# A change to a kernel

A Trainium2 kernel in raw Bass. Each change is traced through the code before it is run; then its result is given, and at the end why.

## The inputs

From the reference program:

~~~python
kernel_name = 'mk_audio_tower_d2_tok_audfeat256_r4_2e3963'
~~~

The reference program's inputs, by name, type and shape:

~~~text
x: float32 [128, 256, 64]
L0_tok_w: float32 [5, 1, 64]
L0_tok_b: float32 [64]
L0_tok_gamma: float32 [64]
L0_tok_beta: float32 [64]
L0_tok_alpha: float32 [64]
L0_attn_W: float32 [64, 64]
L0_ffn_Wq_pk: float32 [64, 512]
L0_ffn_pk_keys: float32 [2, 64, 8, 32]
L0_ffn_Wq: float32 [64, 512]
L0_ffn_keys_table: float32 [32768, 64]
L0_ffn_values_table: float32 [32768, 64]
L0_ffn_Wo: float32 [512, 64]
L1_attn_Wqkv: float32 [64, 192]
L1_attn_Wout: float32 [64, 64]
L1_attn_bout: float32 [64]
L1_attn_gamma: float32 [64]
L1_attn_beta: float32 [64]
L1_ffn_gamma: float32 [64]
L1_ffn_beta: float32 [64]
L1_ffn_Wr: float32 [64, 8]
L1_ffn_br: float32 [8]
L1_ffn_W1: float32 [8, 64, 128]
L1_ffn_b1: float32 [8, 128]
L1_ffn_W2: float32 [8, 128, 64]
L1_ffn_b2: float32 [8, 64]
~~~

## The kernel

This version passes the check below. Parts that the changes do not touch are left out, as marked.

~~~python
from contextlib import ExitStack
import concourse.bass as bass
from concourse import mybir
F32 = mybir.dt.float32
BF16 = mybir.dt.bfloat16
U32 = mybir.dt.uint32
I32 = mybir.dt.int32
ALU = mybir.AluOpType
ACT = mybir.ActivationFunctionType
AX = mybir.AxisListType
B, T_IN, C = 128, 256, 64
TAPS, STRIDE = 5, 2
T = T_IN // STRIDE
PAD_LOW = ((T - 1) * STRIDE + TAPS - T_IN) // 2
HEADS, SIDES, SUBKEYS, DKEY = 8, 2, 64, 32
GROUPS = SIDES * HEADS
TOPK = 16
KV = 2 * C
E, HID = 8, 128
L1_HEADS = 8
NEG = -3.0e38
GATHERED = HEADS - 1
DENSE = HEADS - 1
CHUNKS = SUBKEYS * SUBKEYS // 128
# ... lines 25 to 28 left out
SEGMENTS = []
# ... lines 30 to 34 left out
CAND = _off
# ... lines 36 to 44 left out
def build(nc, x, rows, w_mask_src, wqpk_t, keys_t, wq, table, wo, wqkv, wout, wr, w1, b1_t, w2, dense_t, out):
# ... lines 46 to 48 left out
    def sem(name):
        return ctx.enter_context(nc.semaphore(name))
# ... lines 51 to 53 left out
    ident = sb("ident", [128, 128])
# ... lines 55 to 61 left out
    dense_sb = sb("dense_sb", [128, CHUNKS, KV])
    rank_val = sb("rank_val", [T, SIDES, TOPK], BF16)
    iota_e = sb("iota_e", [T, E])
    table_base = sb("table_base", [T, HEADS])
# ... lines 66 to 100 left out
    top = sb("top", [T, SIDES, HEADS, TOPK])
    top_i = sb("top_i", [T, SIDES, HEADS, TOPK], U32)
    top_f = sb("top_f", [T, SIDES, HEADS, TOPK])
    sim_rest = sb("sim_rest", [T, GROUPS, SUBKEYS])
    cand = sb("cand", [T, HEADS, CAND])
    cand_rest = sb("cand_rest", [T, HEADS, CAND])
    cand_i = sb("cand_i", [T, HEADS, CAND])
    fin = sb("fin", [T, HEADS, TOPK])
    pos_i = sb("pos_i", [T, HEADS, TOPK], U32)
    pos_f = sb("pos_f", [T, HEADS, TOPK])
# ... lines 111 to 116 stand in the diff
    dense_mov = sb("dense_mov", [128, 4, T], BF16)
    dense_inv = [sb(f"dense_inv{p}", [T, 1]) for p in range(2)]
    idx_f = sb("idx_f", [T, HEADS, TOPK])
    idx = [sb(f"idx{p}", [T, HEADS * TOPK], I32) for p in range(2)]
    fin_d = sb("fin_d", [T, HEADS, TOPK])
    fin_e = sb("fin_e", [T, HEADS, TOPK])
    fin_s = sb("fin_s", [T, HEADS])
    fin_r = sb("fin_r", [T, HEADS])
    kv_w = [sb(f"kv_w{p}", [T, HEADS, TOPK]) for p in range(2)]
    gath = [sb(f"gath{p}", [T, GATHERED, TOPK, KV]) for p in range(2)]
    wqpk_sb = gath[1][0:DKEY, 0, 0:8, :].rearrange("d k c -> d (k c)").rearrange("d (g c) -> d g c", g=GROUPS)
    keys_sb = gath[1][0:DKEY, 1, 0:8, :].rearrange("d k c -> d (k c)").rearrange("d (g c) -> d g c", g=GROUPS)
    kv = sb("kv", [T, HEADS, KV])
    prob = sb("prob", [T, HEADS, T])
# ... lines 131 to 137 stand in the diff
    prob_t = sim_rest[:, :, :].rearrange("t g k -> t (g k)").rearrange("t (h i) -> t h i", h=HEADS)
    attn_o = attn_mem[:, 0:HEADS * C]
    attn_o_t = attn_mem[:, HEADS * C:].rearrange("d (c t) -> d c t", t=T)
    dense_e = [sim_rest[:, 4 * g:4 * g + 4, :].rearrange("p a b -> p (a b)").rearrange("p (l t) -> p l t", t=T)
               for g in range(2)]
    dense_w = [sim_rest[:, 4 * g + 8:4 * g + 12, :].rearrange("p a b -> p (a b)").rearrange("p (l t) -> p l t", t=T)
# ... lines 144 to 146 left out
    b_var = sb("b_var", [T, 1])
    b_rstd0 = sb("b_rstd0", [T, 1])
    b_log = sb("b_log", [T, 1])
# ... lines 150 to 182 left out
    p_sim = psum("p_sim", [128, 1024])
    p_back = psum("p_back", [128, 512])
    p_x = psum("p_x", [128, 1024])
    p_y = psum("p_y", [128, 1024])
# ... lines 187 to 208 left out
    sim_mm = sem("sim_mm")
    idx_ready = sem("idx_ready")
    fin_d_ready = sem("fin_d_ready")
    fin_e_ready = sem("fin_e_ready")
# ... lines 213 to 218 stand in the diff
    ranks_tr = sem("ranks_tr")
    dense_mov_ready = sem("dense_mov_ready")
# ... lines 221 to 237 left out
    b_var_ready = sem("b_var_ready")
    b_rstd_ready = sem("b_rstd_ready")
# ... lines 240 to 261 left out
    sums_free = sem("sums_free")
# ... lines 263 to 265 left out
    BUILT = 7
    POOL_CONSTS = 12
# ... lines 268 to 285 stand in the diff
    @block.sync
    def _(sp):
        for dst, src in ((row[:, :], rows), (attn_w[:, :], w_mask_src), (wqpk_sb[:, :, :], wqpk_t),
                         (keys_sb[:, :, :], keys_t), (wq_sb[:, :], wq), (wo_sb[:, :, :], wo),
                         (wqkv_sb[:, :], wqkv), (wout_sb[:, :, :], wout), (wr_sb[:, :], wr), (dense_sb[:, :, :], dense_t)):
            sp.dma_start(dst, src).then_inc(consts_loaded, 16)
# ... lines 292 to 318 left out
        for it in (B // 2 - 2, B // 2 - 1):
            for p in range(2):
                store(it, p)
        for p in range(2):
            sp.wait_ge(out_free[p], 16 * (B // 2 + 1))
    @block.gpsimd
    def _(pool):
        nc.gpsimd.memset(ident[:, :], 0.0).then_inc(pool_ones, 1)
# ... lines 327 to 335 left out
        nc.gpsimd.affine_select(out=causal[:, :], in_=causal[:, :], pattern=[[-1, T]], compare_op=ALU.is_ge,
                                fill=NEG, base=0, channel_multiplier=1).then_inc(pool_consts, 1)
# ... lines 338 to 351 left out
        nc.gpsimd.tensor_copy(ident_bf[:, :], ident[:, :]).then_inc(pool_consts, 1)
# ... lines 353 to 357 left out
        low_half = pair_sel[SUBKEYS:128, :, :].rearrange("k c (l i) -> k (c l) i", l=2)
        pool.wait_ge(pool_consts, 10)
        nc.gpsimd.affine_select(out=low_half, in_=low_half, pattern=[[-1, 2 * CHUNKS], [0, SUBKEYS]],
                                compare_op=ALU.is_equal, fill=0.0, base=0, channel_multiplier=1
                                ).then_inc(pool_consts, 1)
        pool.wait_ge(consts_loaded, 16 * N_CONST_DMAS)
# ... lines 364 to 371 stand in the diff
                        out=gath[p][:, h, k, :], out_offset=None, in_=table[:, :],
                        in_offset=bass.IndirectOffsetOnAxis(ap=idx[p][:, c:c + 1], axis=0),
                    ).then_inc(gathered[p][h], 16)
        with pool.Fori(0, B // 2) as it:
# ... lines 376 to 378 left out
    def _(dve):
        V = nc.vector
        V_sync = dve.drain
# ... lines 382 to 390 left out
        def front_var(src):
# ... lines 392 to 395 left out
            V.tensor_scalar(f_var[:, :], rowstat[:, 1:2], EPS, None, ALU.add).then_inc(f_var_ready, 1)
        def front_norm(dst, src, count, ready):
            dve.wait_ge(f_rstd_ready, count)
            newton(f_var, f_rstd0, f_tmp, f_rstd)
            normalise(dst, src, rowstat[:, 0:1], f_rstd[:, 0:1]).then_inc(ready, 1)
            V_sync()
        def back_var(src):
# ... lines 403 to 406 left out
            V.tensor_scalar(b_var[:, :], b_mv[:, 1:2], EPS, None, ALU.add).then_inc(b_var_ready, 1)
        def back_norm(dst, src, count):
            dve.wait_ge(b_rstd_ready, count)
# ... lines 410 to 413 left out
        def conv(it, p):
            dve.wait_ge(x_loaded[p], 48 * it + 48)
            V.tensor_tensor(taps[:, :, :], xwin[p][:, :, :],
                            rc("conv_w").rearrange("t (k c) -> t k c", k=TAPS), ALU.mult).then_inc(conv_done, 1)
            V_sync()
            V.tensor_reduce(y[:, :], taps[:, :, :].rearrange("t k c -> t c k"), AX.X, ALU.add)
            V_sync()
            V.tensor_tensor(y[:, :], y[:, :], rc("conv_b"), ALU.add)
            V_sync()
            V.bn_stats(stats6[:, :], y[:, :])
            V_sync()
            V.bn_aggr(rowstat[:, :], stats6[:, :]).then_inc(rowstats_ready, 1)
        def deviation(it, p):
            V_sync()
            dve.wait_ge(mean_ready, 2 * it + p + 1)
            V.tensor_copy(tok_mean[:, :], p_front[:, 0:1])
            V_sync()
            V.tensor_tensor(dev[:, :], rowstat[:, 0:1], tok_mean[:, :], ALU.subtract)
            V_sync()
            V.scalar_tensor_tensor(dev_sq[:, :], dev[:, :], dev[:, 0:1], rowstat[:, 1:2], ALU.mult,
                                   ALU.add).then_inc(dev_ready, 1)
        def variance(it, p):
            dve.wait_ge(var_ready, 2 * it + p + 1)
            V.tensor_scalar(f_var[:, :], p_front[:, 1:2], EPS_TOK, None, ALU.add).then_inc(f_var_ready, 1)
# ... lines 438 to 454 left out
        def add_attn0(it, p):
            dve.wait_ge(attn0_mm, 2 * it + p + 1)
            V.tensor_tensor(h1[p][:, :], h0[:, :], p_front[:, 384:448], ALU.add)
            V_sync()
            front_var(h1[p][:, :])
        def norm2(it, p):
            front_norm(xh2[:, :], h1[p][:, :], 3 * (2 * it + p) + 3, xh2_ready)
# ... lines 462 to 470 stand in the diff
            for g in range(GROUPS):
                V.max(tops[:, g, 0:8], sim[:, g, :])
            V_sync()
            for g in range(GROUPS):
                V.max_index(tops_i[:, g, 0:8], tops[:, g, 0:8], sim[:, g, :])
                V.match_replace(sim_rest[:, g, :], tops[:, g, 0:8], sim[:, g, :], NEG)
            V_sync()
            for g in range(GROUPS):
                V.max(tops[:, g, 8:16], sim_rest[:, g, :])
            V_sync()
# ... lines 481 to 515 stand in the diff
                V.tensor_tensor(onehot, onehot, cand_i[:, h, None, :].to_broadcast([T, TOPK, CAND]), ALU.mult)
# ... lines 517 to 526 stand in the diff
                            .to_broadcast([T, TOPK, SIDES, SUBKEYS]), ALU.is_equal)
            V_sync()
            V.tensor_scalar(chosen[:, :], cand_last[:, :], NEG, None, ALU.is_equal)
            V_sync()
            with nc.allow_low_precision(reason="counts of 16 at most"):
                for r0, n, w, off in SEGMENTS:
                    V.tensor_reduce(rank_val[:, 0, r0:r0 + n],
                                    chosen[:, off:off + n * w].rearrange("t (r c) -> t r c", r=n), AX.X, ALU.add)
            V_sync()
            V.tensor_tensor(rank_hot, rank_hot,
                            rank_val[:, :, :].rearrange("t s r -> t r s")[:, :, :, None]
                            .to_broadcast([T, TOPK, SIDES, SUBKEYS]), ALU.mult).then_inc(ranks_ready, 1)
# ... lines 539 to 544 left out
            V.tensor_tensor(kv_w[p][:, :, :], fin_e[:, :, :],
                            fin_r[:, :, None].to_broadcast([T, HEADS, TOPK]), ALU.mult).then_inc(kv_w_ready, 1)
            V_sync()
        def dense_start(it, p):
            dve.wait_ge(ranks_tr, 2 * it + p + 1)
            V.tensor_copy(dense_mov[:, 0, :], p_back[:, 128:256])
            V.tensor_copy(dense_mov[:, 1, :], p_back[:, 0:128])
            V_sync()
            V.tensor_tensor(rest, p_back[:, 0:128], dense_mov[:, 1, :], ALU.subtract)
            V_sync()
            V.tensor_copy(dense_mov[:, 2, :], rest)
            V_sync()
            V.tensor_tensor(dense_mov[:, 3, :], rest, dense_mov[:, 2, :], ALU.subtract).then_inc(dense_mov_ready, 1)
        def dense(it, p, first, end):
            for g in range(first, end):
                dve.wait_ge(dense_e_ready, GROUPS_D * (2 * it + p) + g + 1)
                V.scalar_tensor_tensor(
                    dense_w[g % 2],
                    p_sim[:, 512 * (g % 2):512 * (g % 2) + 512].rearrange("p (l d t) -> p l d t", d=2, t=T)[:, :, 0, :],
# ... lines 564 to 585 stand in the diff
                            row_inv[:, :, None].to_broadcast([T, HEADS, C]), ALU.mult).then_inc(attn_o_ready, 1)
            if ahead is not None:
                norm1(*ahead)
            dve.wait_ge(wo_mm, b + 1)
            V.tensor_tensor(h2[:, :], h1[p][:, :], p_back[:, 0:C], ALU.add)
            V_sync()
            back_var(h2[:, :])
            if following is not None:
                dense(*following, 0, 2)
            back_norm(xh3[:, :], h2[:, :], 4 * b + 1)
            dve.sem_inc(xh3_ready, 1)
            if ahead is not None:
# ... lines 598 to 603 stand in the diff
            if ahead is not None:
                norm2(*ahead)
            if following is not None:
                dense(*following, 4, 6)
# ... lines 608 to 611 left out
            V.scalar_tensor_tensor(l1_a[:, :], p_back[0:C, 128:192], k_inv[:, 0:1], block8[:, :], ALU.mult,
                                   ALU.mult).then_inc(l1_a_ready, 1)
            if following is not None:
                dense(*following, 6, 8)
            dve.wait_ge(l1_o_mm, b + 1)
            V.tensor_tensor(l1_x[:, :, :, :],
                            p_back[0:C, 256:384].rearrange("d (m j) -> d j m", j=L1_HEADS)[:, :, None, :]
                            .to_broadcast([C, L1_HEADS, L1_HEADS, T // L1_HEADS]),
                            block8[:, :].rearrange("d (h e) -> d h e", e=C // L1_HEADS)[:, None, :, 0:1]
# ... lines 621 to 633 stand in the diff
            V.tensor_tensor(z[:, :], z[:, :], rc("l1_beta"), ALU.add)
            V_sync()
            V.tensor_tensor(h3[:, :], h2[:, :], z[:, :], ALU.add)
# ... lines 637 to 645 stand in the diff
            V.tensor_tensor(xn[:, :], xn[:, :], rc("ffn_beta"), ALU.add).then_inc(xn_ready, 1)
            dve.wait_ge(logit_mm, b + 1)
            V.tensor_tensor(logit[:, :], p_back[:, 192:192 + E], rc("br"), ALU.add)
# ... lines 649 to 651 left out
            V.max_index(best_i[:, :], best[:, :], logit[:, :])
            V.tensor_tensor(gap[:, :], best[:, 1:2], best[:, 0:1], ALU.subtract).then_inc(gap_ready, 1)
# ... lines 654 to 661 left out
            V.tensor_tensor(mix[:, 1:2], mix[:, 0:1], gap_e[:, :], ALU.mult)
            V_sync()
            for j in range(2):
                V.tensor_scalar(pick[:, j, :], iota_e[:, :], best_f[:, j:j + 1], mix[:, j:j + 1],
                                ALU.is_equal, ALU.mult)
# ... lines 667 to 672 stand in the diff
            V_sync()
            V.tensor_tensor(y_e[:, :, :], y_e[:, :, :], w_full[:, :, None].to_broadcast([T, E, C]), ALU.mult)
            V_sync()
            V.tensor_reduce(y_sum[:, :], y_e[:, :, :].rearrange("t e c -> t c e"), AX.X, ALU.add)
            V_sync()
            dve.wait_ge(out_free[p], 16 * it + 16)
            V.tensor_tensor(h_out[p][:, :], h3[:, :], y_sum[:, :], ALU.add).then_inc(out_ready, 1)
            V_sync()
# ... lines 681 to 687 stand in the diff
        act.dma_start(w1_sb[:, :, :], w1).then_inc(consts_loaded, 16)
        act.dma_start(w2_sb[:, :, :], w2).then_inc(consts_loaded, 16)
        act.dma_start(b1_sb[:, :], b1_t).then_inc(consts_loaded, 16)
        A.preload_act_table_set("natural_log_exp_and_others")
        act.wait_ge(score_mm, 1)
        for c in range(2):
            last = A.copy(score_w[:, 512 * c:512 * c + 512], p_sim[0:C, 512 * c:512 * c + 512])
        last.then_inc(score_ready, 1)
        def root(var_sem, rstd_sem, count, var, log, rstd0):
            act.wait_ge(var_sem, count)
            A.activation(log[:, :], var[:, :], ACT.Ln)
            act.drain()
            A.activation(rstd0[:, :], log[:, :], ACT.Exp, scale=-0.5).then_inc(rstd_sem, 1)
        def queries(it, p):
            act.wait_ge(q_mm, 2 * it + p + 1)
            for c in range(2):
                last = A.activation(q_t[:, 4 * c:4 * c + 4, :].rearrange("d h t -> d (h t)"),
                                    p_x[0:C, 512 * c:512 * c + 512], ACT.Copy, scale=Q_SCALE)
# ... lines 706 to 717 stand in the diff
            act.wait_ge(gram_mm, 2 * it + p + 1)
            A.copy(gram[:, :], p_front[0:C, 256:320])
            A.copy(xh1_t[:, :], p_front[0:C, 128:256]).then_inc(gram_ready, 1)
        def attn_m_copy(it, p):
            act.wait_ge(attn_m_mm, 2 * it + p + 1)
            A.copy(attn_m[:, :], p_front[0:C, 320:384]).then_inc(attn_m_ready, 1)
        def xh2_copy(it, p):
            act.wait_ge(xh2_tr, 2 * it + p + 1)
            A.copy(xh2_t[p][:, :], p_front[0:C, 128:256]).then_inc(xh2_t_ready, 1)
        def tokens(it, p):
            front_root(it, p, 1)
            front_root(it, p, 2)
            gram_copies(it, p)
# ... lines 731 to 740 stand in the diff
            pass
        def dense(it, p, first, end):
            for g in range(first, end):
                act.wait_ge(pair_mm, GROUPS_D * (2 * it + p) + g + 1)
                A.activation(
                    dense_e[g % 2],
                    p_sim[:, 512 * (g % 2):512 * (g % 2) + 512].rearrange("p (l d t) -> p l d t", d=2, t=T)[:, :, 1, :],
                    ACT.Exp).then_inc(dense_e_ready, 1)
        def back(it, p, following, ahead):
            b = 2 * it + p
# ... lines 751 to 761 stand in the diff
                act.wait_ge(out_ready, b)
            for c in range(2):
                last = A.copy(k_t[:, 4 * c:4 * c + 4, :].rearrange("d h t -> d (h t)"),
# ... lines 765 to 771 left out
            if ahead is not None:
                front_root(*ahead, 1)
            act.wait_ge(prob_tr, b + 1)
            for c in range(2):
                last = A.copy(prob_t[:, 4 * c:4 * c + 4, :].rearrange("j h i -> j (h i)"),
                              p_x[:, 512 * c:512 * c + 512])
# ... lines 778 to 783 stand in the diff
                gram_copies(*ahead)
            root(b_var_ready, b_rstd_ready, 4 * b + 1, b_var, b_log, b_rstd0)
            if following is not None:
                dense(*following, 0, 2)
            if ahead is not None:
                attn_m_copy(*ahead)
            act.wait_ge(xh3_tr, b + 1)
            A.copy(xh3_t[:, :], p_back[0:C, 64:192]).then_inc(xh3_t_ready, 1)
            if ahead is not None:
# ... lines 793 to 798 stand in the diff
            A.activation(ek_t[:, :], p_back[0:C, 256:384], ACT.Exp, bias=neg_kmax[:, 0:1],
                         accum_out=k_sum[:, 0:1]).then_inc(ek_t_ready, 1)
            act.wait_ge(ek_tr, b + 1)
            A.copy(ek[:, :], p_back[:, 64:128]).then_inc(ek_ready, 1)
# ... lines 803 to 816 stand in the diff
            A.activation(gap_e[:, :], gap[:, :], ACT.Exp).then_inc(gap_e_ready, 1)
            act.wait_ge(hid_mm, b + 1)
            for e in range(E):
# ... lines 820 to 826 stand in the diff
        TR = nc.tensor.transpose
        pe.wait_ge(consts_loaded, 16 * N_CONST_DMAS)
        pe.wait_ge(pool_consts, POOL_CONSTS)
        for g in range(GROUPS):
            last = M(p_sim[0:C, SUBKEYS * g:SUBKEYS * g + SUBKEYS], wqpk_sb[:, g, :], keys_sb[:, g, :],
# ... lines 832 to 834 left out
        def queries(it, p):
            for h in range(HEADS):
                last = M(p_x[0:C, T * h:T * h + T], wq_sb[:, C * h:C * h + C], xh2_t[p][:, :],
# ... lines 838 to 849 stand in the diff
            hold(pe, rowstats_ready, 2 * it + p + 1)
            M(p_front[:, 0:1], mean_w[:, :], rowstat[:, 0:1], start=True, stop=True).then_inc(mean_ready, 1)
        def variance(it, p):
            hold(pe, dev_ready, 2 * it + p + 1)
            M(p_front[:, 1:2], mean_w[:, :], dev_sq[:, :], start=True, stop=True).then_inc(var_ready, 1)
        def gram_product(it, p):
            hold(pe, xh1_ready, 2 * it + p + 1)
            TR(p_front[0:C, 128:256], xh1[:, :], ident[:, :])
            M(p_front[0:C, 256:320], xh1[:, :], xh1[:, :], start=True, stop=True).then_inc(gram_mm, 1)
        def attn_m_product(it, p):
            hold(pe, gram_ready, 2 * it + p + 1)
            M(p_front[0:C, 320:384], attn_w[:, :], gram[:, :], start=True, stop=True).then_inc(attn_m_mm, 1)
        def attn0_product(it, p):
            hold(pe, attn_m_ready, 2 * it + p + 1)
            M(p_front[:, 384:448], xh1_t[:, :], attn_m[:, :], start=True, stop=True).then_inc(attn0_mm, 1)
        def xh2_transpose(it, p):
            hold(pe, xh2_ready, 2 * it + p + 1)
            TR(p_front[0:C, 128:256], xh2[:, :], ident[:, :]).then_inc(xh2_tr, 1)
        def scores(it, p):
            hold(pe, xh2_t_ready, 2 * it + p + 1)
            for c in range(2):
                last = M(p_sim[:, 512 * c:512 * c + 512], xh2_t[p][:, :], score_w[:, 512 * c:512 * c + 512],
                         start=True, stop=True)
            last.then_inc(sim_mm, 1)
# ... lines 874 to 883 stand in the diff
            for r in range(TOPK):
                last = M(p_back[:, 128:256], rank_hot[:, r, :, :].rearrange("t s i -> t (s i)"), ident_bf[:, :],
                         start=(r == 0), stop=(r == TOPK - 1))
            last.then_inc(ranks_tr, 1)
        def pair_sums(it, p, g):
            if g == 0:
                hold(pe, dense_mov_ready, 2 * it + p + 1)
            if g >= 2:
                hold(pe, dense_w_ready, GROUPS_D * (2 * it + p) + g - 1)
            for l in range(PER_GROUP):
                sel = pair_sel[:, PER_GROUP * g + l, :]
                at = 512 * (g % 2) + 256 * l
                M(p_sim[:, at:at + 256], sel, dense_mov[:, 0:2, :].rearrange("p a t -> p (a t)"),
                  start=True, stop=False, skip_group_check=True)
                M(p_sim[:, at + 128:at + 256], sel, dense_mov[:, 2, :], start=False, stop=False,
                  skip_group_check=True)
                last = M(p_sim[:, at + 128:at + 256], sel, dense_mov[:, 3, :], start=False, stop=True,
                         skip_group_check=True)
            last.then_inc(pair_mm, 1)
        def dense_product(it, p, g):
# ... lines 904 to 910 stand in the diff
                pair_sums(it, p, g)
                if g > first:
                    dense_product(it, p, g - 1)
            dense_product(it, p, end - 1)
        def back(it, p, following, ahead):
            b = 2 * it + p
# ... lines 917 to 937 stand in the diff
            last.then_inc(prob_tr, 1)
            hold(pe, prob_t_ready, b + 1)
            for h in range(HEADS):
                last = M(p_y[:, C * h:C * h + C], prob_t[:, h, :], kv[:, h, C:KV], start=True, stop=True)
            last.then_inc(attn_mm, 1)
            hold(pe, attn_o_ready, b + 1)
# ... lines 944 to 958 left out
            TR(p_back[0:C, 64:192], xh3[:, :], ident[:, :]).then_inc(xh3_tr, 1)
# ... lines 960 to 969 left out
            TR(p_back[:, 64:128], ek_t[:, :], ident[0:C, 0:C]).then_inc(ek_tr, 1)
# ... lines 971 to 975 left out
            M(p_back[0:C, 128:192], ek[:, :], l1_q[:, :], start=True, stop=True).then_inc(l1_a_mm, 1)
            hold(pe, l1_a_ready, b + 1)
            M(p_back[0:C, 256:384], l1_a[:, :], l1_v_t[:, :], start=True, stop=True).then_inc(l1_o_mm, 1)
            if following is not None:
                dense(*following, 6, 8)
            hold(pe, l1_x_ready, b + 1)
            for j in range(L1_HEADS):
                last = M(p_back[:, 0:C], l1_x[:, j, :, :].rearrange("d h m -> d (h m)"), wout_sb[:, j, :],
                         start=(j == 0), stop=(j == L1_HEADS - 1))
# ... lines 985 to 1004 stand in the diff
    import concourse.bacc as bacc
    from concourse.bass_utils import run_bass_kernel_spmd
    g = {k: np.asarray(v) for k, v in inputs.items()}
    spread = {"conv_w": g["L0_tok_w"], "conv_b": g["L0_tok_b"], "tok_gamma": g["L0_tok_gamma"],
              "tok_beta": g["L0_tok_beta"], "tok_alpha": g["L0_tok_alpha"], "bout": g["L1_attn_bout"],
              "l1_gamma": g["L1_attn_gamma"], "l1_beta": g["L1_attn_beta"], "ffn_gamma": g["L1_ffn_gamma"],
              "ffn_beta": g["L1_ffn_beta"], "br": g["L1_ffn_br"], "b2": g["L1_ffn_b2"]}
    rows = np.concatenate([spread[n].reshape(-1) for n in ROWS])
    arrays = {
        "x": g["x"],
        "rows": np.broadcast_to(rows[None, :], (T, ROW_WORDS)),
        "attn_w": g["L0_attn_W"],
        "wqpk_t": g["L0_ffn_Wq_pk"].reshape(C, GROUPS, DKEY).transpose(2, 1, 0),
        "keys_t": g["L0_ffn_pk_keys"].transpose(3, 0, 2, 1).reshape(DKEY, GROUPS, SUBKEYS),
# ... lines 1019 to 1037 left out
~~~

## The check

Each version is built for the chip and then run in the instruction-level simulator with its race detector on. The run must end, and the outputs must be finite and agree with the reference within bounds. A version can fail by a data race, a semaphore race, a deadlock, NaN or inf, wrong values, a read of memory that it has not written, or a refusal by the build. The simulator fills memory that was never written with NaN and refuses most reads of bytes that still belong to an earlier tile. The race detector takes semaphore waits and drains, with what follows from them, as order. Queue order serves between TensorE's matmuls and transposes, except in the row-tile case below; on another engine it does not order a compute instruction's write after an earlier compute instruction's read, whatever the distance. It also counts as data races, when nothing orders them, two engines on one PSUM bank and 32-partition quadrant, reads included; two matmuls from different row tiles of one tiling mode into one bank and quadrant; and two Pool instructions in which different Q7 cores both read or both write the same 16 partitions, the cores being counted from each operand's start partition. A wait on an engine's compute instruction covers its earlier compute instructions. Most reads of SBUF or PSUM bytes last written under another tensor's name are refused, padding included.

## Change 1, to the kernel above

~~~diff
--- before.py
+++ after.py
@@ -111,6 +111,7 @@
     onehot_mem = sb("onehot_mem", [T, TOPK * SUBKEYS])
     onehot = onehot_mem[:, 0:TOPK * CAND].rearrange("t (k c) -> t k c", k=TOPK)
     rank_hot = onehot_mem[:, :].bitcast(BF16).rearrange("t (r s i) -> t r s i", r=TOPK, s=SIDES)
+    rest = onehot_mem[:, 0:T]
     cand_last = sb("cand_last", [T, CAND])
     chosen = sb("chosen", [T, CAND])
     below = taps[:, 2:4, :]
@@ -131,7 +132,6 @@
     q_t = prob[0:C, :, :]
     attn_mem = sb("attn_mem", [T, 2 * HEADS * C])
     k_t = attn_mem[0:C, :].rearrange("d (h t) -> d h t", h=HEADS)
-    rest = attn_mem[:, HEADS * C:HEADS * C + T]
     neg_max = sb("neg_max", [T, HEADS])
     row_sum = sb("row_sum", [T, HEADS])
     row_inv = sb("row_inv", [T, HEADS])
@@ -213,6 +213,7 @@
     kv_w_ready = sem("kv_w_ready")
     gathered = [[sem(f"gathered{p}_{h}") for h in range(GATHERED)] for p in range(2)]
     scaled = sem("scaled")
+    scaled_dve = sem("scaled_dve")
     kv_mm = sem("kv_mm")
     kv_ready = sem("kv_ready")
     ranks_ready = sem("ranks_ready")
@@ -268,18 +269,25 @@
     def hold(eng, s, value):
         eng.wait_ge(s, value)
         eng.sem_inc(waits_passed, 1)
-    EARLY = 6
-    def over_batches(eng, tokens, select, dense_start, dense, back):
+    DECODED = 3
+    BY_ACT = 5
+    FIRST = 2
+    def at_sum(h):
+        slot = h if h == DENSE else h + 4 if h < 3 else h - 3
+        return slice(KV * slot, KV * slot + KV)
+    def over_batches(eng, tokens, subkeys, select, dense_start, dense, back):
         tokens(0, 0)
+        subkeys(0, 0)
         select(0, 0, None)
         dense_start(0, 0)
         dense(0, 0, 0, GROUPS_D)
         tokens(0, 1)
+        subkeys(0, 1)
+        select(0, 1, (0, 0))
         with eng.Fori(0, B // 2 - 1) as it:
             for p in range(2):
-                select(it + (p + 1) // 2, 1 - p, (it, p))
                 back(it, p, (it + (p + 1) // 2, 1 - p), (it + 1, p))
-        select(B // 2 - 1, 1, (B // 2 - 1, 0))
+                select(it + 1, p, (it + (p + 1) // 2, 1 - p))
         back(B // 2 - 1, 0, (B // 2 - 1, 1), None)
         back(B // 2 - 1, 1, None, None)
     block = ctx.enter_context(nc.Block())
@@ -364,8 +372,8 @@
         nc.gpsimd.affine_select(out=attn_w[:, :], in_=attn_w[:, :], pattern=[[1, C]], compare_op=ALU.is_gt,
                                 fill=0.0, base=0, channel_multiplier=-1).then_inc(pool_consts, 1)
         def gather(it, p):
-            hold(pool, idx_ready, 2 * it + p + 1)
             for h in range(GATHERED):
+                hold(pool, idx_ready, GATHERED * (2 * it + p) + h + 1)
                 for k in range(TOPK):
                     c = h * TOPK + k
                     nc.gpsimd.indirect_dma_start(
@@ -462,9 +470,8 @@
         def tokens(it, p):
             for step in (conv, deviation, variance, prelu, norm1, add_attn0, norm2):
                 step(it, p)
-        def select(it, p, before):
-            b = 2 * it + p
-            hold(dve, sim_mm, b + 1)
+        def subkeys(it, p):
+            hold(dve, sim_mm, 2 * it + p + 1)
             sim = p_sim[:, :].rearrange("t (g k) -> t g k", g=GROUPS)
             tops = top[:, :, :, :].rearrange("t s h k -> t (s h) k")
             tops_i = top_i[:, :, :, :].rearrange("t s h k -> t (s h) k")
@@ -481,35 +488,8 @@
             for g in range(GROUPS):
                 V.max_index(tops_i[:, g, 8:16], tops[:, g, 8:16], sim_rest[:, g, :])
             V_sync()
-            V.tensor_tensor(top_f[:, 0], top_i[:, 0], table_base[:, :, None].to_broadcast([T, HEADS, TOPK]),
-                            ALU.add)
-            V.tensor_scalar(top_f[:, 1], top_i[:, 1], float(SUBKEYS), None, ALU.mult)
-            V_sync()
-            for src, dst in ((top, cand), (top_f, cand_i)):
-                for r0, n, w, off in SEGMENTS:
-                    o = dst[:, :, off:off + n * w].rearrange("t h (r c) -> t h r c", r=n)
-                    a = src[:, 0, :, r0:r0 + n, None].to_broadcast([T, HEADS, n, w])
-                    c = src[:, 1, :, None, 0:w].to_broadcast([T, HEADS, n, w])
-                    V.tensor_tensor(o, a, c, ALU.add)
-            V_sync()
-            for h in range(HEADS):
-                V.max(fin[:, h, 0:8], cand[:, h, :])
-            V_sync()
-            for h in range(HEADS):
-                V.max_index(pos_i[:, h, 0:8], fin[:, h, 0:8], cand[:, h, :])
-                V.match_replace(cand_rest[:, h, :], fin[:, h, 0:8], cand[:, h, :], NEG)
-            V_sync()
-            for h in range(HEADS):
-                V.max(fin[:, h, 8:16], cand_rest[:, h, :])
-            V_sync()
-            for h in range(HEADS):
-                V.max_index(pos_i[:, h, 8:16], fin[:, h, 8:16], cand_rest[:, h, :])
-            V_sync()
-            V.tensor_copy(pos_f[:, :, :], pos_i[:, :, :])
-            V.tensor_tensor(fin_d[:, :, :], fin[:, :, :], fin[:, :, 0:1].to_broadcast([T, HEADS, TOPK]),
-                            ALU.subtract).then_inc(fin_d_ready, 1)
-            V_sync()
-            for h in range(GATHERED):
+        def decode(it, p, first, end):
+            for h in range(first, end):
                 V.tensor_tensor(onehot, iota_cand[:, None, :].to_broadcast([T, TOPK, CAND]),
                                 pos_f[:, h, :, None].to_broadcast([T, TOPK, CAND]), ALU.is_equal)
                 V_sync()
@@ -517,10 +497,49 @@
                 V_sync()
                 V.tensor_reduce(idx_f[:, h, :], onehot, AX.X, ALU.add)
                 V_sync()
-            V.tensor_copy(idx[p][:, 0:GATHERED * TOPK],
-                          idx_f[:, 0:GATHERED, :].rearrange("t h k -> t (h k)")).then_inc(idx_ready, 1)
+                V.tensor_copy(idx[p][:, TOPK * h:TOPK * h + TOPK], idx_f[:, h, :]).then_inc(idx_ready, 1)
+        def weigh(it, p, h):
+            dve.wait_ge(gathered[p][h], 16 * TOPK * it + 16 * TOPK)
+            V.tensor_tensor(gath[p][:, h, :, :], gath[p][:, h, :, :],
+                            kv_w[p][:, h, :, None].to_broadcast([T, TOPK, KV]), ALU.mult).then_inc(scaled_dve, 1)
+        def select(it, p, before):
+            b = 2 * it + p
+            if before is not None:
+                weigh(*before, BY_ACT)
+            V.tensor_tensor(top_f[:, 0], top_i[:, 0], table_base[:, :, None].to_broadcast([T, HEADS, TOPK]),
+                            ALU.add)
+            V.tensor_scalar(top_f[:, 1], top_i[:, 1], float(SUBKEYS), None, ALU.mult)
+            V_sync()
+            for src, dst in ((top, cand), (top_f, cand_i)):
+                for r0, n, w, off in SEGMENTS:
+                    o = dst[:, :, off:off + n * w].rearrange("t h (r c) -> t h r c", r=n)
+                    a = src[:, 0, :, r0:r0 + n, None].to_broadcast([T, HEADS, n, w])
+                    c = src[:, 1, :, None, 0:w].to_broadcast([T, HEADS, n, w])
+                    V.tensor_tensor(o, a, c, ALU.add)
+            V_sync()
+            for h in range(HEADS):
+                V.max(fin[:, h, 0:8], cand[:, h, :])
+            V_sync()
+            for h in range(HEADS):
+                V.max_index(pos_i[:, h, 0:8], fin[:, h, 0:8], cand[:, h, :])
+                V.match_replace(cand_rest[:, h, :], fin[:, h, 0:8], cand[:, h, :], NEG)
+            V_sync()
+            for h in range(HEADS):
+                V.max(fin[:, h, 8:16], cand_rest[:, h, :])
+            V_sync()
+            for h in range(HEADS):
+                V.max_index(pos_i[:, h, 8:16], fin[:, h, 8:16], cand_rest[:, h, :])
+            V_sync()
+            V.tensor_copy(pos_f[:, :, :], pos_i[:, :, :])
+            V.tensor_tensor(fin_d[:, :, :], fin[:, :, :], fin[:, :, 0:1].to_broadcast([T, HEADS, TOPK]),
+                            ALU.subtract).then_inc(fin_d_ready, 1)
+            V_sync()
+            decode(it, p, 0, GATHERED if before is None else DECODED)
+            if before is not None:
+                for h in range(BY_ACT + 1, GATHERED):
+                    weigh(*before, h)
             V.match_replace(cand_last[:, :], fin[:, DENSE, 8:16], cand_rest[:, DENSE, :], NEG)
-            V.tensor_tensor(below, sim.rearrange("t (s h) k -> t s h k", s=SIDES)[:, :, DENSE, :],
+            V.tensor_tensor(below, p_sim[:, :].rearrange("t (s h k) -> t s h k", s=SIDES, h=HEADS)[:, :, DENSE, :],
                             top[:, :, DENSE, 0:1].to_broadcast([T, SIDES, SUBKEYS]), ALU.subtract)
             V.tensor_tensor(rank_hot, iota_k[:, None, None, :].to_broadcast([T, TOPK, SIDES, SUBKEYS]),
                             top_i[:, :, DENSE, :].rearrange("t s r -> t r s")[:, :, :, None]
@@ -564,22 +583,29 @@
                     float(SUBKEYS), dense_e[g % 2], ALU.is_gt, ALU.mult).then_inc(dense_w_ready, 1)
         def back(it, p, following, ahead):
             b = 2 * it + p
+            if following is not None:
+                dense_start(*following)
+            else:
+                for h in range(BY_ACT, GATHERED):
+                    weigh(it, p, h)
+            if ahead is not None:
+                conv(*ahead)
+                deviation(*ahead)
+                variance(*ahead)
             dve.wait_ge(s_mm, b + 1)
             V.tensor_tensor(prob[:, :, :], p_y[:, :].rearrange("t (h j) -> t h j", h=HEADS),
                             causal[:, None, :].to_broadcast([T, HEADS, T]), ALU.add)
             V_sync()
             V.tensor_reduce(neg_max[:, :], prob[:, :, :], AX.X, ALU.max, negate=True).then_inc(neg_max_ready, 1)
             if following is not None:
-                dense_start(*following)
-            if ahead is not None:
-                conv(*ahead)
-                deviation(*ahead)
-                variance(*ahead)
+                decode(*following, DECODED, DECODED + 1)
             dve.wait_ge(prob_ready, b + 1)
             V.reciprocal(row_inv[:, :], row_sum[:, :])
             V_sync()
             if ahead is not None:
                 prelu(*ahead)
+            if following is not None:
+                decode(*following, DECODED + 1, DECODED + 2)
             dve.wait_ge(attn_mm, b + 1)
             V.tensor_tensor(attn_o.rearrange("t (h d) -> t h d", h=HEADS),
                             p_y[:, 0:512].rearrange("t (h d) -> t h d", h=HEADS),
@@ -598,6 +624,8 @@
                 add_attn0(*ahead)
             if following is not None:
                 dense(*following, 2, 4)
+            if following is not None:
+                decode(*following, DECODED + 2, DECODED + 3)
             dve.wait_ge(qkv_mm, b + 1)
             V.tensor_reduce(neg_kmax[:, :], p_back[0:C, 256:384], AX.X, ALU.max, negate=True
                             ).then_inc(neg_kmax_ready, 1)
@@ -621,13 +649,13 @@
                             .to_broadcast([C, L1_HEADS, L1_HEADS, T // L1_HEADS]), ALU.mult
                             ).then_inc(l1_x_ready, 1)
             if following is not None:
-                dense(*following, 8, 12)
+                decode(*following, DECODED + 3, DECODED + 4)
             dve.wait_ge(l1_mm, b + 1)
             V.tensor_tensor(z[:, :], p_back[:, 0:C], rc("bout"), ALU.add)
             V_sync()
             back_var(z[:, :])
             if following is not None:
-                dense(*following, 12, 14)
+                dense(*following, 8, 12)
             back_norm(z[:, :], z[:, :], 4 * b + 2)
             V.tensor_tensor(z[:, :], z[:, :], rc("l1_gamma"), ALU.mult)
             V_sync()
@@ -637,9 +665,11 @@
             V_sync()
             back_var(h3[:, :])
             if following is not None:
-                dense(*following, 14, 16)
+                dense(*following, 12, 14)
             back_norm(xn[:, :], h3[:, :], 4 * b + 3)
             back_var(xn[:, :])
+            if following is not None:
+                dense(*following, 14, 16)
             back_norm(xn[:, :], xn[:, :], 4 * b + 4)
             V.tensor_tensor(xn[:, :], xn[:, :], rc("ffn_gamma"), ALU.mult)
             V_sync()
@@ -667,6 +697,8 @@
             V_sync()
             V.tensor_tensor(w_full[:, :], pick[:, 0, :], pick[:, 1, :], ALU.add)
             V_sync()
+            if ahead is not None:
+                subkeys(*ahead)
             dve.wait_ge(y_mm, b + 1)
             V.tensor_tensor(y_e[:, :, :], p_y[:, 0:512].rearrange("t (e c) -> t e c", e=E),
                             rc("b2").rearrange("t (e c) -> t e c", e=E), ALU.add).then_inc(sums_free, 1)
@@ -681,7 +713,7 @@
         dve.sem_inc(sums_free, 1)
         dve.wait_ge(consts_loaded, 16 * N_CONST_DMAS)
         dve.wait_ge(pool_consts, POOL_CONSTS)
-        over_batches(dve, tokens, select, dense_start, dense, back)
+        over_batches(dve, tokens, subkeys, select, dense_start, dense, back)
     @block.scalar
     def _(act):
         A = nc.scalar
@@ -706,12 +738,16 @@
             last.then_inc(q_ready, 1)
         def weigh(it, p, first, end):
             act.wait_ge(kv_w_ready, 2 * it + p + 1)
-            for h in range(first, end):
-                act.wait_ge(gathered[p][h], 16 * TOPK * it + 16 * TOPK)
-                for k in range(TOPK):
+            half = TOPK // 2
+            for at in range(int(2 * first), int(2 * end)):
+                h = at // 2
+                if at % 2 == 0:
+                    act.wait_ge(gathered[p][h], 16 * TOPK * it + 16 * TOPK)
+                for k in range(at % 2 * half, at % 2 * half + half):
                     last = A.activation(gath[p][:, h, k, :], gath[p][:, h, k, :], ACT.Copy,
                                         scale=kv_w[p][:, h, k:k + 1])
-                last.then_inc(scaled, 1)
+                if at % 2 == 1:
+                    last.then_inc(scaled, 1)
         def front_root(it, p, nth):
             root(f_var_ready, f_rstd_ready, 3 * (2 * it + p) + nth, f_var, f_log, f_rstd0)
         def gram_copies(it, p):
@@ -731,10 +767,12 @@
             attn_m_copy(it, p)
             front_root(it, p, 3)
             xh2_copy(it, p)
+        def subkeys(it, p):
+            pass
         def select(it, p, before):
             if before is not None:
                 queries(*before)
-                weigh(*before, 0, EARLY)
+                weigh(*before, 0 if isinstance(it, int) else FIRST, BY_ACT)
             act.wait_ge(fin_d_ready, 2 * it + p + 1)
             A.activation(fin_e[:, :, :], fin_d[:, :, :], ACT.Exp).then_inc(fin_e_ready, 1)
         def dense_start(it, p):
@@ -751,11 +789,11 @@
             last_batch = isinstance(b, int) and b == B - 1
             if last_batch:
                 queries(it, p)
-            weigh(it, p, 0 if last_batch else EARLY, GATHERED)
+                weigh(it, p, FIRST, BY_ACT)
             act.wait_ge(kv_mm, GATHERED * b + GATHERED)
-            A.copy(kv[:, 0:4, :].rearrange("t h d -> t (h d)"), p_y[:, 0:512])
-            A.copy(kv[:, 4:GATHERED, :].rearrange("t h d -> t (h d)"), p_y[:, 512:KV * GATHERED])
-            A.activation(kv[:, DENSE, :], p_y[:, KV * DENSE:KV * HEADS], ACT.Copy,
+            A.copy(kv[:, 3:GATHERED, :].rearrange("t h d -> t (h d)"), p_y[:, 0:512])
+            A.copy(kv[:, 0:3, :].rearrange("t h d -> t (h d)"), p_y[:, 512:KV * GATHERED])
+            A.activation(kv[:, DENSE, :], p_y[:, at_sum(DENSE)], ACT.Copy,
                          scale=dense_inv[p][:, 0:1]).then_inc(kv_ready, 1)
             act.wait_ge(k_tr, b + 1)
             if last_batch:
@@ -778,6 +816,8 @@
             last.then_inc(prob_t_ready, 1)
             if ahead is not None:
                 front_root(*ahead, 2)
+            if following is not None:
+                weigh(*following, 0, 1)
             act.wait_ge(attn_o_tr, b + 1)
             A.copy(attn_o_t[:, :, :].rearrange("d c t -> d (c t)"), p_y[:, 512:1024]).then_inc(attn_o_t_ready, 1)
             if ahead is not None:
@@ -793,6 +833,7 @@
                 front_root(*ahead, 3)
             if following is not None:
                 dense(*following, 2, 4)
+                weigh(*following, 1, 1.5)
             act.wait_ge(neg_kmax_ready, b + 1)
             A.activation(l1_q[:, :], p_back[:, 192:256], ACT.Copy, scale=Q_SCALE)
             A.copy(l1_v_t[:, :], p_back[0:C, 384:512])
@@ -803,14 +844,18 @@
             if ahead is not None:
                 xh2_copy(*ahead)
             if following is not None:
-                dense(*following, 4, 12)
+                dense(*following, 4, 6)
+                weigh(*following, 1.5, FIRST)
+                dense(*following, 6, 8)
             root(b_var_ready, b_rstd_ready, 4 * b + 2, b_var, b_log, b_rstd0)
             if following is not None:
+                dense(*following, 8, 12)
+            root(b_var_ready, b_rstd_ready, 4 * b + 3, b_var, b_log, b_rstd0)
+            if following is not None:
                 dense(*following, 12, 14)
-            root(b_var_ready, b_rstd_ready, 4 * b + 3, b_var, b_log, b_rstd0)
+            root(b_var_ready, b_rstd_ready, 4 * b + 4, b_var, b_log, b_rstd0)
             if following is not None:
                 dense(*following, 14, 16)
-            root(b_var_ready, b_rstd_ready, 4 * b + 4, b_var, b_log, b_rstd0)
             act.wait_ge(xn_tr, b + 1)
             A.copy(xn_t[:, :], p_back[0:C, 64:192]).then_inc(xn_t_ready, 1)
             act.wait_ge(gap_ready, b + 1)
@@ -820,7 +865,7 @@
                 last = A.activation(hid[:, e, :], p_x[:, HID * e:HID * e + HID], ACT.Gelu, bias=b1_sb[:, e:e + 1])
             last.then_inc(hid_ready, 1)
             A.preload_act_table_set("natural_log_exp_and_others")
-        over_batches(act, tokens, select, dense_start, dense, back)
+        over_batches(act, tokens, subkeys, select, dense_start, dense, back)
     @block.tensor
     def _(pe):
         M = nc.tensor.matmul
@@ -838,12 +883,16 @@
                          start=True, stop=True)
             last.then_inc(q_mm, 1)
         def sum_rows(it, p, first, end):
-            if first == 0:
-                hold(pe, sums_free, 2 * it + p + 1)
+            b = 2 * it + p
             for h in range(first, end):
-                hold(pe, scaled, GATHERED * (2 * it + p) + h + 1)
+                if h == FIRST:
+                    hold(pe, sums_free, b + 1)
+                if h < BY_ACT:
+                    hold(pe, scaled, BY_ACT * b + h + 1)
+                else:
+                    hold(pe, scaled_dve, (GATHERED - BY_ACT) * b + h - BY_ACT + 1)
                 for k in range(TOPK):
-                    last = M(p_y[:, KV * h:KV * h + KV], ident[:, :], gath[p][:, h, k, :],
+                    last = M(p_y[:, at_sum(h)], ident[:, :], gath[p][:, h, k, :],
                              start=(k == 0), stop=(k == TOPK - 1))
                 last.then_inc(kv_mm, 1)
         def mean(it, p):
@@ -874,10 +923,12 @@
         def tokens(it, p):
             for step in (mean, variance, gram_product, attn_m_product, attn0_product, xh2_transpose, scores):
                 step(it, p)
+        def subkeys(it, p):
+            pass
         def select(it, p, before):
             if before is not None:
                 queries(*before)
-                sum_rows(*before, 0, EARLY)
+                sum_rows(*before, 0 if isinstance(it, int) else FIRST, BY_ACT)
         def dense_start(it, p):
             hold(pe, ranks_ready, 2 * it + p + 1)
             TR(p_back[:, 0:128], below.rearrange("t s i -> t (s i)"), ident[:, :])
@@ -904,7 +955,7 @@
             hold(pe, dense_w_ready, GROUPS_D * (2 * it + p) + g + 1)
             for l in range(PER_GROUP):
                 c = PER_GROUP * g + l
-                M(p_y[:, KV * DENSE:KV * HEADS], dense_w[g % 2][:, l, :], dense_sb[:, c, :],
+                M(p_y[:, at_sum(DENSE)], dense_w[g % 2][:, l, :], dense_sb[:, c, :],
                   start=(c == 0), stop=(c == CHUNKS - 1))
         def dense(it, p, first, end):
             for g in range(first, end):
@@ -917,21 +968,21 @@
             last_batch = isinstance(b, int) and b == B - 1
             if last_batch:
                 queries(it, p)
-            sum_rows(it, p, 0 if last_batch else EARLY, GATHERED)
+            sum_rows(it, p, FIRST if last_batch else BY_ACT, GATHERED)
+            if following is not None:
+                dense_start(*following)
             hold(pe, kv_ready, b + 1)
             for h in range(HEADS):
                 last = TR(p_x[0:C, T * h:T * h + T], kv[:, h, 0:C], ident[:, :])
             last.then_inc(k_tr, 1)
+            if ahead is not None:
+                mean(*ahead)
+                variance(*ahead)
             hold(pe, q_ready, b + 1)
             hold(pe, k_t_ready, b + 1)
             for h in range(HEADS):
                 last = M(p_y[:, T * h:T * h + T], q_t[:, h, :], k_t[:, h, :], start=True, stop=True)
             last.then_inc(s_mm, 1)
-            if following is not None:
-                dense_start(*following)
-            if ahead is not None:
-                mean(*ahead)
-                variance(*ahead)
             hold(pe, prob_ready, b + 1)
             for h in range(HEADS):
                 last = TR(p_x[:, T * h:T * h + T], prob[:, h, :], ident[:, :])
@@ -985,20 +1036,24 @@
             last.then_inc(l1_mm, 1)
             if following is not None:
                 dense(*following, 8, 16)
-            if ahead is not None:
-                scores(*ahead)
             hold(pe, xn_ready, b + 1)
             TR(p_back[0:C, 64:192], xn[:, :], ident[:, :]).then_inc(xn_tr, 1)
             hold(pe, xn_t_ready, b + 1)
             M(p_back[:, 192:192 + E], xn_t[:, :], wr_sb[:, :], start=True, stop=True).then_inc(logit_mm, 1)
+            if ahead is not None:
+                scores(*ahead)
             for e in range(E):
                 last = M(p_x[:, HID * e:HID * e + HID], w1_sb[:, e, :], xn_t[:, :], start=True, stop=True)
             last.then_inc(hid_mm, 1)
+            if following is not None:
+                sum_rows(*following, 0, 1)
             hold(pe, hid_ready, b + 1)
             for e in range(E):
                 last = M(p_y[:, C * e:C * e + C], hid[:, e, :], w2_sb[:, e, :], start=True, stop=True)
             last.then_inc(y_mm, 1)
-        over_batches(pe, tokens, select, dense_start, dense, back)
+            if following is not None:
+                sum_rows(*following, 1, FIRST)
+        over_batches(pe, tokens, subkeys, select, dense_start, dense, back)
     ctx.close()
 def kernel(**inputs):
     import numpy as np
~~~

### Trace

1. Hunks in order.
- `rest` moves from `attn_mem` to `onehot_mem[:, 0:T]`.
- New semaphore `scaled_dve`.
- New constants DECODED=3, BY_ACT=5, FIRST=2, and `at_sum`, which permutes `p_y` slots. `over_batches` now runs `back` and then `select` two batches on, with a separate `subkeys`.
- Pool waits for `idx_ready` per head.
- DVE: `subkeys` and `decode` are split off from `select`, and `weigh` is new. `back` runs `dense_start` and `conv` first, spreads `decode` over the batch, shifts the `dense` pieces and calls `subkeys(*ahead)` near its end.
- ACT: half-head `weigh`, permuted kv copies, shifted roots and dense pieces.
- PE: `sum_rows` is split at 0, 1, 2, 5 and 7. `dense_start`, `mean` and `scores` move.

2. Schedule. The prologue does `select(0,0,None)` and then `select(0,1,(0,0))`. At it=0, p=0: back b=0, following (0,1), ahead (1,0); then select(1,0) with before (0,1). At p=1: back b=1, following (1,0), ahead (1,1); then select(1,1) with before (1,0). A middle trip, it=30: back 60, select 62 with before 61, back 61, select 63 with before 62. At it=62, p=1 the last select is 127 with before 126. Then come back 126 (following 127) and back 127. Every batch is selected once.

3. Are all indices decoded? Batch 0 decodes 0..6. Every other batch decodes 0..2 in `select` and then 3, 4, 5, 6 in the preceding batch's `back`, giving 7 increments. Pool waits for `GATHERED * (2 * it + p) + h + 1`: batch 1 head 0 is 8, batch 127 head 6 is 896. The counts match.

4. ACT weighing. In `back(b)`, `weigh(*following, 0, 1)` covers at=0,1; `(1, 1.5)` covers at=2; `(1.5, FIRST)` covers at=3 and increments. `select` covers at=4..9. That is five `scaled` increments a batch. Batch 0 gets 0..5 in one go because its `it` is an int. Batch 127 gets heads 0 and 1 in back 126 and 2..4 in its own back. PE waits for `BY_ACT * b + h + 1`, in the same order. DVE does heads 5 and 6 and PE waits for 2b+1 and 2b+2; batch 127's two are done at the top of its `back`. These agree too.

5. Can a weigh wait for ever? ACT in `back(b)` needs heads 0 and 1 of b+1, whose indices came from `select(b+1)`. DVE's wait at the top of `select` needs head 5 of `before`, decoded in the back just finished. Pool depends only on `idx_ready`. Neither wait blocks its own supply.

6. Reuse of `gath[p]` and `idx[p]`. The first write for b+2 is in `select(b+2)`, after `back(b)`, where DVE passed `s_mm`. PE issued that after all `sum_rows(b)`, which held on ACT's and DVE's scaling, itself behind `gathered`. The DMA reads of `idx` and the PE reads of `gath` are thus ordered. The constants in `gath[1]` are read by PE before `sim_mm`, so batch 1 is safe.

7. `rest` in `onehot_mem`. Its bytes overlap `rank_hot`. DVE writes it after `dve.wait_ge(ranks_tr, ...)`, when PE has finished reading. Its last read has no drain right behind it; does `decode` overwrite it as an unordered write after read? With `ahead`, conv contains `V_sync()`; without it, the prob add is followed by `V_sync()` before decode. Both paths drain. The tensor name is the same throughout, so no foreign-name read arises.

8. `below` is `taps[:, 2:4]`. `conv(*ahead)` writes taps after `dense_start`, hence after `ranks_tr`, which follows PE's transpose of `below`. The early position of `dense_start` closes this.

9. Waiting cycle at the top of `back`. DVE: ranks_tr, mean_ready, var_ready, s_mm. PE: sum_rows, dense_start, kv_ready, k_tr, mean, variance, q_ready, k_t_ready, s_mm. ACT: kv_mm, kv_ready, k_tr, k_t. ACT's kv copy needs only sum_rows, and its k_t copy only k_tr, which precedes PE's mean, and in the last batch also `out_ready` for the batch before. DVE feeds mean without needing s_mm. No cycle. ACT's `front_root(*ahead, 1)` finds `f_var_ready` already raised.

10. `p_y`. Heads 3..6 take slots 0..3; heads 0..2 take 4..6; dense keeps 7. ACT copies `kv[:, 3:GATHERED]` from 0:512 and `kv[:, 0:3]` from 512:896, which is right. The early head 0 writes cols 512:640 with start=True, which by the Trainium skill (PSUM page) clears the whole bank's written-bits but not its data. Would this break the dense accumulation in 896:1024? Its last product is in `dense(*following, 8, 16)`, issued earlier, so nothing accumulates afterwards. y uses 0:512 only.

11. Bank conflicts on `p_y`. While PE writes head 1 in the upper bank, DVE reads y from the lower bank. ACT's earlier read of 512:1024 was waited for through `attn_o_t_ready` (PE's hold stands in left-out lines). The first lower-bank sum is head 3, behind `hold(pe, sums_free, b + 1)` at head 2. The initial increment plus one per back gives b+1 exactly. Batch 127 starts at head 2, so it has the hold also.

12. `p_sim` and `sim_rest`. `scores(*ahead)` follows dense_product 15, held on `dense_w_ready`; ACT's and DVE's reads are finished. DVE's `subkeys` waits for `sim_mm`, covering PE's reads of dense_w and prob_t before it overwrites `sim_rest`. The later `below` read of `p_sim` precedes `ranks_ready`, and PE's next pair_sums come after that. `top` and `top_i` are last read in the previous select and drained.

13. Shifted dense against roots. DVE: var 4b+2, dense 8..11, norm 2, var 4b+3, dense 12..13, norm 3, var 4b+4, dense 14..15, norm 4. ACT: root 2, dense 8..11, root 3, dense 12..13, root 4, dense 14..15. The orders mesh. PE's dense(8,16) then completes before xn_ready. `b_rstd0` is rewritten only after DVE's norm has read it, since the next var comes later.

14. `p_back` and `p_x`. dense_start's writes follow ranks_ready, later than DVE's logit read. DVE's reads of it finish before `attn_o_ready`, ahead of PE's next `p_back` write. Queries write `p_x` after hid_ready; k_tr overwrites it after kv_ready, behind ACT's q_t copy. `q_t` lies on prob, as `hid` does, whose PE reads end at y_mm; PE issues the queries after that, and ACT writes `q_t` after its wait for q_mm.

15. `k_t` and `attn_mem`. PE's reads of attn_o_t for b-1 precede kv_mm(b); DVE no longer writes `rest` there. `kv` is overwritten after kv_mm(b), later than attn_mm(b-1).

16. Operands. DVE weigh reads two SBUF tensors both starting at partition 0. `idx` and `idx_f[:, h, :]` are both [T,16]. No SBUF is added, one semaphore is. The SP loop is left out; its waits see conv earlier within the same batch order.

17. Weighing: no fault was found. The riskiest new access is `rest` over `rank_hot`, closed by `dve.wait_ge(ranks_tr, 2 * it + p + 1)`; next is the early sum into the dense bank, closed by PE order. The forecast is a pass, with residual doubt over the left-out lines.

Verdict before the run: it passes the check (chance of passing: 85 in 100).

### Result

The version passed the check.

## Why change 1 passed

A near version failed with a data race:

~~~text
RaceCondition: Single-core race (core 0)
WRITE(idx0) without proper synchronization with prior op READ(idx0) that updates gathered0_0 to 272, but this WRITE only waited on gathered0_0 >= 256.
Prior Instruction I-201 :  PL DMACopy out=[dt.float32@gath0_set:[[14336, 128], [1, 128]]] in=[dt.float32@in_table_set:[[128, 32768], [1, 128]], dt.int32@idx0_set:[[128, 128], [1, 1]], R[Pool_last_index_199]] queue=qPoolDynamic mode=Copy oob_is_err=True cce_op=AluOpType.bypass single_packet=False ant_dge_precooked=False  update:S[gathered0_0]+=16
[cut]
~~~

From that version to this one (the hunks that bear on the fault; 18 others are left out):

~~~diff
--- before.py
+++ after.py
@@ -607,6 +613,4 @@
             if ahead is not None:
                 norm1(*ahead)
-            if following is not None:
-                decode(*following, DECODED + 2, DECODED + 3)
             dve.wait_ge(wo_mm, b + 1)
             V.tensor_tensor(h2[:, :], h1[p][:, :], p_back[:, 0:C], ALU.add)
@@ -622,5 +626,5 @@
                 dense(*following, 2, 4)
             if following is not None:
-                decode(*following, DECODED + 3, DECODED + 4)
+                decode(*following, DECODED + 2, DECODED + 3)
             dve.wait_ge(qkv_mm, b + 1)
             V.tensor_reduce(neg_kmax[:, :], p_back[0:C, 256:384], AX.X, ALU.max, negate=True
@@ -638,6 +642,4 @@
             if following is not None:
                 dense(*following, 6, 8)
-            if following is not None:
-                decode(*following, DECODED + 4, DECODED + 5)
             dve.wait_ge(l1_o_mm, b + 1)
             V.tensor_tensor(l1_x[:, :, :, :],
@@ -648,5 +650,5 @@
                             ).then_inc(l1_x_ready, 1)
             if following is not None:
-                dense(*following, 8, 12)
+                decode(*following, DECODED + 3, DECODED + 4)
             dve.wait_ge(l1_mm, b + 1)
             V.tensor_tensor(z[:, :], p_back[:, 0:C], rc("bout"), ALU.add)
~~~

`idx_ready` is where this could most easily have broken. Pool gathers head `h` of batch b once the count reaches `GATHERED * (2 * it + p) + h + 1`, so each batch must raise it exactly 7 times. Batch 0 decodes all seven in `select`. For every later batch `select` decodes heads 0, 1 and 2, and `back` then decodes 3, 4, 5 and 6, ending with `decode(*following, DECODED + 3, DECODED + 4)`.

The near version also had `decode(*following, DECODED + 4, DECODED + 5)`. With `DECODED = 3` that is head 7, the dense head, and one increment too many. After batches 0 and 1 its count is 7 + 8 = 15, which is exactly Pool's threshold for head 0 of batch 2 (7 × 2 + 0 + 1). The gather can therefore read `idx0` before batch 2's head 0 is decoded.

The message fits. The read is column 0 of `idx0`, the first gather of the second round on `gathered0_0` (256 + 16 = 272), while the write has waited only for batch 0's 256. The message does not name the write's instruction; likely it is the `V.tensor_copy` into `idx[p]` for head 0 of batch 2. The deciding rule is the counting in the code, and the message confirms it.

On a chip. No chip run of this version is shown, and a pass in the simulator leaves that open.

The trace in hindsight. The forecast was right. Step 3 decided it: it counts 3 + 4 increments a batch against Pool's thresholds, the count that the near version breaks. Step 6 covers the other direction, reuse of `idx` after the earlier gathers.

One false detail is in step 4: "Batch 0 gets 0..5 in one go". `weigh` runs `range(0, 10)` over halves there, which is heads 0..4; its total of five `scaled` increments is right.

Steps 11 and 16 rested partly on left-out lines, PE's hold on `attn_o_t_ready` and the SP loop. The simulator pass settles those doubts for the check only.

To carry over. When work that raises a counting semaphore is split into pieces spread over a loop body, list the ranges and check that they cover each index exactly once per batch, because one surplus increment lets the consumer start the next batch's item before it is written.
